# A change to a kernel

A Trainium2 kernel in Tile. Each change is traced through the code before it is run; then its result is given, and at the end why.

## The inputs

The reference program's inputs, by name, type and shape:

~~~text
x: float32 [16, 1024, 256]
adj: int32 [16, 1024, 1024]
L0_gnn_Wq: float32 [256, 256]
L0_gnn_bq: float32 [256]
L0_gnn_Wk: float32 [256, 256]
L0_gnn_bk: float32 [256]
L0_gnn_Wv: float32 [256, 256]
L0_gnn_bv: float32 [256]
L0_gnn_Wo: float32 [256, 256]
L0_gnn_bo: float32 [256]
L1_gnn_a_0: float32 [256, 1]
L1_gnn_a_1: float32 [256, 1]
L1_gnn_a_2: float32 [256, 1]
L1_gnn_a_3: float32 [256, 1]
~~~

## The kernel

This version passes the check below. Lines that stand in the diff are not repeated here, as marked.

~~~python
from contextlib import ExitStack
import concourse.bass as bass
import concourse.tile as tile
from concourse import mybir
from concourse.masks import make_identity
from concourse._compat import with_exitstack
F32 = mybir.dt.float32
F32R = mybir.dt.float32r
BF16 = mybir.dt.bfloat16
I32 = mybir.dt.int32
U16 = mybir.dt.uint16
AF = mybir.ActivationFunctionType
ALU = mybir.AluOpType
AX = mybir.AxisListType
P = 128
HEADS = 8
HD = 32
GROUP = 4
N_KINDS = 4
EPS = 1e-5
# ... lines 21 to 27 stand in the diff
    ctx: ExitStack,
    tc: tile.TileContext,
    x: bass.AP,
    adj: bass.AP,
    wq: bass.AP,
    bq: bass.AP,
    wk: bass.AP,
    bk: bass.AP,
    wv: bass.AP,
    bv: bass.AP,
    wo: bass.AP,
    bo: bass.AP,
    a_0: bass.AP,
    a_1: bass.AP,
    a_2: bass.AP,
    a_3: bass.AP,
    out: bass.AP,
):
    nc = tc.nc
    B, N, D = x.shape
    NT = N // P
# ... lines 49 to 69 stand in the diff
    with nc.allow_non_contiguous_dma(reason="a few hundred elements, once"):
        nc.sync.dma_start(out=bq_t, in_=bq.rearrange("(c p) -> p c", p=P))
        nc.sync.dma_start(out=bk_t, in_=bk.rearrange("(c p) -> p c", p=P))
        for k, a in enumerate((a_0, a_1, a_2, a_3)):
            nc.sync.dma_start(out=a_t[:, :, k], in_=a.rearrange("(c p) o -> p (c o)", p=P))
    bv_t = const.tile([P, D], F32, name="bv_t")
    bo_t = const.tile([P, D], F32, name="bo_t")
    nc.sync.dma_start(out=bv_t, in_=bv.partition_broadcast(P))
    nc.sync.dma_start(out=bo_t, in_=bo.partition_broadcast(P))
    def transposed_weight(w, name):
        rows = work.tile([P, NC, D], F32, tag="p", name=f"{name}_rows", bufs=4)
        nc.sync.dma_start(out=rows, in_=w.rearrange("(c p) f -> p c f", p=P))
        wt = const.tile([P, NC, D], F32, name=name)
        tr = ps_tr.tile([P, 4, P], F32, tag="tr", name=f"{name}_tr")
        for fc in range(NC):
            for oc in range(NC):
                nc.tensor.transpose(tr[:, fc * NC + oc, :], rows[:, oc, fc * P : (fc + 1) * P], ident)
        nc.vector.tensor_copy(wt.rearrange("p c f -> p (c f)"), tr.rearrange("p c f -> p (c f)"))
        return wt
    wqT = transposed_weight(wq, "wqT")
    wkT = transposed_weight(wk, "wkT")
    wvT = transposed_weight(wv, "wvT")
    woT = transposed_weight(wo, "woT")
    def norm_of(mv, n, tag):
        g = nc.gpsimd
        shape = [P, n]
        ve = small.tile(shape, F32, tag=f"ve{tag}")
        g.tensor_scalar(ve, mv[:, :, 1], EPS, None, ALU.add)
        half = small.tile(shape, F32, tag=f"half{tag}")
        g.tensor_scalar(half, ve, -0.5, None, ALU.mult)
        first = small.tile(shape, I32, tag=f"first{tag}")
        g.tensor_scalar(first, ve.bitcast(I32), -0.5, float(0x5F3759DF), ALU.mult, ALU.add)
        r = small.tile(shape, F32, tag=f"r{tag}")
        g.tensor_copy(r, first.bitcast(F32))
        for _ in range(3):
            sq = small.tile(shape, F32, tag=f"sq{tag}")
            g.tensor_tensor(sq, r, r, ALU.mult)
            g.tensor_tensor(sq, sq, half, ALU.mult)
            g.tensor_scalar(sq, sq, 1.5, None, ALU.add)
            g.tensor_tensor(r, r, sq, ALU.mult)
        shift = small.tile(shape, F32, tag=f"shift{tag}")
        g.tensor_tensor(shift, mv[:, :, 0], r, ALU.mult)
        g.tensor_scalar(shift, shift, -1.0, None, ALU.mult)
        return r, shift
    def stats_of(xt, mv):
        st = small.tile([P, nc.vector.BN_STATS_DIM], F32, tag="bnst")
        nc.vector.bn_stats(out=st, in_=xt)
        nc.vector.bn_aggr(out=mv, in_=st)
    qds, kds, vs, keysets = {}, {}, {}, {}
    class Piece:
# ... lines 120 to 125 stand in the diff
            if tag == "pT":
                return ptp.tile(shape, dtype, tag=tag, name=tag)
            return work.tile(shape, dtype, tag=tag, name=tag, bufs=4 if tag == "p" else bufs)
        def load(self):
            self.x = self.buffer(0, [P, self.n, D])
            nc.sync.dma_start(
                out=self.x, in_=x[self.b, self.cols, :].rearrange("(t p) d -> p t d", p=P)
            )
        def stats(self):
            mv = small.tile([P, self.n, nc.vector.BN_AGGR_DIM], F32, tag=f"mv0{self.n}")
            for t in range(self.n):
                stats_of(self.x[:, t, :], mv[:, t, :])
            self.norm = norm_of(mv, self.n, f"0{self.n}")
        def normed(self):
            r, shift = self.norm
            self.h = self.buffer(1, [P, self.n, D])
            for t in range(self.n):
                nc.scalar.activation(
                    self.h[:, t, :], self.x[:, t, :], AF.Relu,
                    bias=shift[:, t : t + 1], scale=r[:, t : t + 1],
                )
# ... lines 147 to 170 stand in the diff
                    lhsT=wT[:, fc, oc * P : (oc + 1) * P],
                    rhs=self.hT[:, fc, :],
# ... lines 173 to 183 stand in the diff
                lo, ps, bias[:, oc : oc + 1], hi.bitcast(F32), ALU.add, ALU.subtract
            )
# ... lines 186 to 196 stand in the diff
                vs[b] = graph.tile([P, NT, D], F32, tag="v", name=f"v_{b}")
            for t in range(self.n):
                ps = ps_acc.tile([P, D], F32, tag="acc", name="vproj")
                self.vproj = ps
                for fc in range(NC):
                    nc.tensor.matmul(
                        ps,
                        lhsT=self.hT[:, fc, t * P : (t + 1) * P],
                        rhs=wvT[:, fc, :],
                        start=(fc == 0),
                        stop=(fc == NC - 1),
                    )
                if self.n > 1:
                    self.biased(t)
        def biased(self, t=0):
# ... lines 212 to 222 stand in the diff
        def __init__(self, b, t):
            self.b, self.t = b, t
            self.rows = slice(t * P, (t + 1) * P)
            self.probs, self.turned = {}, {}
        def load_queries(self):
            self.qt = work.tile([P, HEADS, P], F32R, tag="qt")
            for twice in range(2):
                nc.sync.dma_start(
                    out=self.qt[twice * 2 * HD : (twice + 1) * 2 * HD].bitcast(F32),
                    in_=qds[self.b].rearrange("c r l d n -> (l d) (c r) n")[:, :, self.rows],
                )
        def load(self):
            self.adj = work.tile([P, N], I32, tag="adj")
            nc.sync.dma_start(out=self.adj, in_=adj[self.b, self.rows, :])
# ... lines 237 to 255 stand in the diff
                cols = slice(nh * HALF, (nh + 1) * HALF)
                nc.tensor.matmul(
                    self.ps[:, cols],
                    lhsT=self.qt[:, h, :],
                    rhs=keysets[self.b][h][:, cols],
                    start=True,
                    stop=True,
                )
        def softmax_max(self, h):
            p = work.tile([P, N], F32, tag="p", bufs=4)
            nmx = small.tile([P, 1], F32, tag="nmx")
            nc.vector.tensor_tensor_reduce(
                out=p, in0=self.ps, in1=self.neg, scale=-SCALE, scalar=FLOOR,
                op0=ALU.add, op1=ALU.min, accum_out=nmx,
            )
            self.probs[h] = (p, nmx)
        def softmax_exp(self, h):
            p, nmx = self.probs[h]
            nc.scalar.activation(p, p, AF.Exp, bias=nmx, scale=-1.0, accum_out=self.sums[:, h : h + 1])
        def turn(self, h, half):
# ... lines 276 to 308 stand in the diff
                nc.tensor.matmul(
# ... lines 310 to 318 stand in the diff
            stats_of(self.x1, mv[:, 0, :])
            self.norm = norm_of(mv, 1, "1")
            if self.t == 0:
# ... lines 322 to 327 stand in the diff
            )
        def turn_normed(self):
# ... lines 330 to 336 stand in the diff
            jj = half * 4 + j
            nc.tensor.transpose(tr[:, j, :], p[:, jj * P : (jj + 1) * P], ident)
        copy(pT[:, half * 4 : half * 4 + 4, :], tr)
    class Edges:
        def __init__(self, b, t):
            self.b, self.t = b, t
            self.rows = slice(t * P, (t + 1) * P)
        def load(self):
# ... lines 345 to 352 stand in the diff
                    self.ha[:, c], h1Ts[self.b][:, c, self.rows], a_t[:, c, 0:1], 0.0, ALU.mult, ALU.add
# ... lines 354 to 360 stand in the diff
                self.e = ps_e.tile([P, N], F32, tag="e", name="e")
            for c in range(NC):
                nc.tensor.matmul(
                    self.e[:, cols],
                    lhsT=self.ha[:, c, :],
                    rhs=h1Ts[self.b][:, c, cols],
                    start=(c == 0),
                    stop=(c == NC - 1),
                )
        def softmax_max(self):
            self.sel = work.tile([P, N], F32, tag="sel", bufs=1)
            top = small.tile([P, 1], F32, tag="top")
            nc.vector.tensor_tensor_reduce(
                out=self.sel, in0=self.e, in1=self.neg, scale=-1.0, scalar=3e38,
                op0=ALU.add, op1=ALU.min, accum_out=top,
            )
            self.nmx = small.tile([P, 1], F32, tag="nmx1")
            nc.vector.scalar_tensor_tensor(self.nmx, top, SLOPE, top, ALU.mult, ALU.min)
            nc.vector.scalar_tensor_tensor(self.sel, self.sel, SLOPE, self.sel, ALU.mult, ALU.min)
        def softmax_exp(self):
            self.total = small.tile([P, 1], F32, tag="total")
            nc.scalar.activation(
                self.sel, self.sel, AF.Exp, bias=self.nmx, scale=-1.0, accum_out=self.total
# ... lines 384 to 393 stand in the diff
            for j in range(half * NT // 2, (half + 1) * NT // 2):
                nc.tensor.matmul(
                    self.o, lhsT=self.pT[:, j, :], rhs=h1s[self.b][:, j, :],
                    start=(j == 0), stop=(j == NT - 1),
                )
        def store(self):
            rec = small.tile([P, 1], F32, tag="rec1")
            nc.vector.reciprocal(rec, self.total)
            ot = work.tile([P, D], F32, tag="ot")
            nc.vector.scalar_tensor_tensor(ot, self.o, rec, self.x1, ALU.mult, ALU.add)
            nc.sync.dma_start(out=out[self.b, self.rows, :], in_=ot)
    def layer_1_of_kinds(b):
        h1 = graph.tile([P, NT, D], F32, tag="h1", name=f"h1g_{b}")
        h1T = graph.tile([P, NC, N], F32, tag="h1T", name=f"h1Tg_{b}")
        for t in range(NT):
            rows = slice(t * P, (t + 1) * P)
            xt = work.tile([P, D], F32, tag="x1")
            nc.sync.dma_start(out=xt, in_=x1ds[b][rows, :])
            mv = small.tile([P, 1, nc.vector.BN_AGGR_DIM], F32, tag="mv1")
            stats_of(xt, mv[:, 0, :])
            r, shift = norm_of(mv, 1, "1")
            nc.scalar.activation(h1[:, t, :], xt, AF.Relu, bias=shift[:, 0:1], scale=r[:, 0:1])
            tr = ps_acc.tile([P, NC, P], F32, tag="acc", name="trn")
            for c in range(NC):
                nc.tensor.transpose(tr[:, c, :], h1[:, t, c * P : (c + 1) * P], ident)
            nc.scalar.copy(h1T[:, :, rows], tr)
        for t in range(NT):
            rows = slice(t * P, (t + 1) * P)
            at = work.tile([P, N], I32, tag="adj")
# ... lines 423 to 429 stand in the diff
            for k in range(N_KINDS):
                ha = work.tile([P, NC, P], F32, tag="ha")
                for c in range(NC):
                    nc.gpsimd.tensor_scalar(
                        ha[:, c], h1T[:, c, rows], a_t[:, c, k : k + 1], 0.0, ALU.mult, ALU.add
                    )
                is_k = work.tile([P, N], U16, tag="neg")
                nc.vector.tensor_scalar(is_k, code, float(k + 1), None, ALU.is_equal)
                e = ps_e.tile([P, N], F32, tag="e", name="eg")
                for nh in range(N // HALF):
                    cols = slice(nh * HALF, (nh + 1) * HALF)
                    for c in range(NC):
                        nc.tensor.matmul(
                            e[:, cols], lhsT=ha[:, c, :], rhs=h1T[:, c, cols],
                            start=(c == 0), stop=(c == NC - 1),
                        )
                nc.vector.copy_predicated(sel, is_k, e)
            nc.vector.scalar_tensor_tensor(sel, sel, SLOPE, sel, ALU.mult, ALU.max)
            nmx = small.tile([P, 1], F32, tag="nmx1")
            nc.vector.tensor_reduce(nmx, sel, AX.X, ALU.max, negate=True)
            total = small.tile([P, 1], F32, tag="total")
            nc.scalar.activation(sel, sel, AF.Exp, bias=nmx, scale=1.0, accum_out=total)
            pT = ptp.tile([P, NT, P], F32, tag="pT1", name="pT1g", bufs=1)
            for half in range(2):
                turn_half(sel, pT, half)
            o = ps_acc.tile([P, D], F32, tag="acc", name="og")
            for j in range(NT):
                nc.tensor.matmul(o, lhsT=pT[:, j, :], rhs=h1[:, j, :], start=(j == 0), stop=(j == NT - 1))
            rec = small.tile([P, 1], F32, tag="rec1")
            nc.vector.reciprocal(rec, total)
            ot = work.tile([P, D], F32, tag="ot")
            nc.vector.scalar_tensor_tensor(ot, o, rec, xt, ALU.mult, ALU.add)
            nc.sync.dma_start(out=out[b, rows, :], in_=ot)
    def attend_of(s):
        return Attend(*divmod(s, NT)) if 0 <= s < B * NT else None
    def edges_of(s):
        s -= LAG
        return Edges(*divmod(s, NT)) if 0 <= s < B * NT else None
    def piece_of(s):
        s += LEAD
        return Piece(*divmod(s, NT)) if s < B * NT else None
    with tc.manual_schedule():
        first = [Piece(0, 0, 4), Piece(0, 4, 4)]
        piece_was = Piece(1, 0)
        for piece in (*first, piece_was):
            piece.load()
        for piece in (*first, piece_was):
            piece.stats()
            piece.normed()
        for piece in first:
            piece.turn()
        for piece in first:
# ... lines 482 to 504 stand in the diff
                ending, eh = (now, h - 1) if h >= 1 else (was, HEADS - 1)
                turning, th = (now, h - 2) if h >= 2 else (was, HEADS + h - 2)
                if now:
# ... lines 508 to 616 stand in the diff
            skip_runtime_bounds_check_because="the result of a comparison is 0 or 1",
        )
    with tc.If(found(B) > 0):
        for b in range(B):
            with tc.If(found(b) > 0):
                layer_1_of_kinds(b)
_INS = [
    "x", "adj",
    "L0_gnn_Wq", "L0_gnn_bq", "L0_gnn_Wk", "L0_gnn_bk", "L0_gnn_Wv", "L0_gnn_bv", "L0_gnn_Wo", "L0_gnn_bo",
    "L1_gnn_a_0", "L1_gnn_a_1", "L1_gnn_a_2", "L1_gnn_a_3",
]
def kernel(**inputs):
    import numpy as np
    import concourse.bacc as bacc
    from concourse.bass_utils import run_bass_kernel_spmd
    nc = bacc.Bacc("TRN2", target_bir_lowering=False, num_devices=1)
    arrays, args = {}, []
    for name in _INS:
        a = np.ascontiguousarray(inputs[name])
        arrays[f"in_{name}"] = a
        args.append(nc.dram_tensor(f"in_{name}", a.shape, mybir.dt.from_np(a.dtype), kind="ExternalInput").ap())
    shape = inputs["x"].shape
    args.append(nc.dram_tensor("out_0", shape, F32, kind="ExternalOutput").ap())
    with tile.TileContext(nc) as tc:
        gnn_kernel(tc, *args)
    r = run_bass_kernel_spmd(nc, [arrays], core_ids=[0])
    return r.results[0]["out_0"]
~~~

## The check

Each version is built for the chip and then run in the instruction-level simulator with its race detector on. The run must end, and the outputs must be finite and agree with the reference within bounds. A version can fail by a data race, a semaphore race, a deadlock, NaN or inf, wrong values, a read of memory that it has not written, or a refusal by the build. The simulator fills memory that was never written with NaN and refuses most reads of bytes that still belong to an earlier tile. Tile gives a tile its slot at its first write; tiles of one tag take their slots in the order in which the code first writes them, while other ready work may be reordered; a deadlock over slots is found when the kernel is built. The race detector takes semaphore waits and drains, with what follows from them, as order. Queue order serves between TensorE's matmuls and transposes, except in the row-tile case below; on another engine it does not order a compute instruction's write after an earlier compute instruction's read, whatever the distance. It also counts as data races, when nothing orders them, two engines on one PSUM bank and 32-partition quadrant, reads included; two matmuls from different row tiles of one tiling mode into one bank and quadrant; and two Pool instructions in which different Q7 cores both read or both write the same 16 partitions, the cores being counted from each operand's start partition. A wait on an engine's compute instruction covers its earlier compute instructions. Most reads of SBUF or PSUM bytes last written under another tensor's name are refused, padding included.

## Change 1, to the kernel above

~~~diff
--- before.py
+++ after.py
@@ -21,7 +21,7 @@
 SLOPE = 0.2
 NEG_INF = -9000000000000000.0
 MASKED = -1e30
-KIND = 1
+BY_BLOCKS = (0, 2, 4, 6)
 FLOOR = 1e28
 @with_exitstack
 def gnn_kernel(
@@ -49,21 +49,24 @@
     NC = D // P
     SCALE = HD ** (-0.5)
     HALF = 512
+    NB = P // HD
     LAG = NT + 1
     LEAD = NT + 1
     const = ctx.enter_context(tc.tile_pool(name="const", bufs=1))
     graph = ctx.enter_context(tc.tile_pool(name="graph", bufs=2))
     keys = ctx.enter_context(tc.tile_pool(name="keys", bufs=1))
     work = ctx.enter_context(tc.tile_pool(name="work", bufs=2))
-    ptp = ctx.enter_context(tc.tile_pool(name="ptp", bufs=5))
+    ptp = ctx.enter_context(tc.tile_pool(name="ptp", bufs=8))
     dram = ctx.enter_context(tc.tile_pool(name="dram", bufs=2, space=bass.MemoryType.DRAM))
     small = ctx.enter_context(tc.tile_pool(name="small", bufs=4))
     ps_s = ctx.enter_context(tc.tile_pool(name="ps_s", bufs=1, space=bass.MemoryType.PSUM))
     ps_e = ctx.enter_context(tc.tile_pool(name="ps_e", bufs=1, space=bass.MemoryType.PSUM))
     ps_tr = ctx.enter_context(tc.tile_pool(name="ps_tr", bufs=2, space=bass.MemoryType.PSUM))
-    ps_acc = ctx.enter_context(tc.tile_pool(name="ps_acc", bufs=2, space=bass.MemoryType.PSUM))
+    ps_acc = ctx.enter_context(tc.tile_pool(name="ps_acc", bufs=4, space=bass.MemoryType.PSUM))
     ident = const.tile([P, P], F32, name="ident")
     make_identity(nc, ident)
+    less_half = const.tile([P, 1], F32, name="less_half")
+    nc.vector.memset(less_half, -0.5)
     bq_t = const.tile([P, NC], F32, name="bq_t")
     bk_t = const.tile([P, NC], F32, name="bk_t")
     a_t = const.tile([P, NC, N_KINDS], F32, name="a_t")
@@ -120,6 +123,7 @@
         def __init__(self, b, first, n=1):
             self.b, self.first, self.n = b, first, n
             self.cols = slice(first * P, (first + n) * P)
+            self.projected, self.halved = [], []
             self.tags = ("xin", "h0", "hT", "hi", "lo") if n == 1 else ("adj", "pT", "qt", "p", "p")
         def buffer(self, i, shape, dtype=F32, bufs=2):
             tag = self.tags[i]
@@ -147,24 +151,30 @@
         def turn(self):
             self.hT = self.buffer(2, [P, NC, self.n * P])
             for c in range(NC):
-                if c == 0 or self.n > 1:
-                    tr = ps_acc.tile([P, NC if self.n == 1 else self.n, P], F32, tag="acc", name="trn0")
+                if self.n > 1:
+                    tr = ps_tr.tile([P, self.n, P], F32, tag="tr", name="trn0")
+                elif c == 0:
+                    tr = ps_acc.tile([P, NC, P], F32, tag="acc", name="trn0")
                 for t in range(self.n):
                     nc.tensor.transpose(
                         tr[:, c if self.n == 1 else t, :], self.h[:, t, c * P : (c + 1) * P], ident
                     )
                 if self.n > 1:
                     nc.scalar.copy(self.hT[:, c, :], tr.rearrange("p t n -> p (t n)"))
-            if self.n == 1:
-                nc.scalar.copy(self.hT, tr)
+            self.h_ps = tr
+        def turned(self):
+            nc.scalar.copy(self.hT, self.h_ps)
         def project(self, which, oc):
             wT, bias = ((wkT, bk_t), (wqT, bq_t))[which]
             b, w = self.b, self.n * P
             if b not in kds:
-                kds[b] = dram.tile([NC, GROUP, 2, 2, HD, N], F32, tag="kd", name=f"kd_{b}")
+                kds[b] = dram.tile([NC, GROUP, 2, HD, N], F32, tag="kd", name=f"kd_{b}")
             if b not in qds and which == 1:
                 qds[b] = dram.tile([NC, GROUP, 2, HD, N], F32, tag="qd", name=f"qd_{b}")
-            ps = ps_acc.tile([P, w], F32, tag="acc", name="proj")
+            if self.n > 1:
+                ps = ps_tr.tile([P, w], F32, tag="tr", name="proj")
+            else:
+                ps = ps_acc.tile([P, w], F32, tag="acc", name="proj")
             for fc in range(NC):
                 nc.tensor.matmul(
                     ps,
@@ -173,11 +183,14 @@
                     start=(fc == 0),
                     stop=(fc == NC - 1),
                 )
-            hi = self.buffer(3, [P, w], F32R, 4)
+            self.projected.append((which, oc, ps, bias))
+        def high(self):
+            which, oc, ps, bias = self.projected.pop(0)
+            hi = self.buffer(3, [P, self.n * P], F32R, 4)
             nc.scalar.activation(hi, ps, AF.Identity, bias=bias[:, oc : oc + 1])
-            self.projected = (which, oc, ps, bias, hi)
+            self.halved.append((which, oc, ps, bias, hi))
         def split(self):
-            which, oc, ps, bias, hi = self.projected
+            which, oc, ps, bias, hi = self.halved.pop(0)
             b, w = self.b, self.n * P
             lo = self.buffer(4, [P, w], F32R, 4)
             nc.vector.scalar_tensor_tensor(
@@ -186,11 +199,8 @@
             for part, src in enumerate((hi, lo)):
                 rows = src.bitcast(F32)
                 queue = nc.scalar if self.n > 1 and part == 1 else nc.sync
-                if which == 0:
-                    for twice in range(2):
-                        queue.dma_start(out=kds[b][oc, :, part, twice, :, self.cols], in_=rows)
-                else:
-                    queue.dma_start(out=qds[b][oc, :, part, :, self.cols], in_=rows)
+                halves = (kds, qds)[which][b]
+                queue.dma_start(out=halves[oc, :, part, :, self.cols], in_=rows)
         def values(self):
             b = self.b
             if b not in vs:
@@ -212,11 +222,24 @@
             nc.vector.tensor_tensor(vs[self.b][:, self.first + t, :], self.vproj, bv_t, ALU.add)
     def load_key(b, h):
         kt = keys.tile([P, N], F32R, tag=f"k{h}", name=f"k{h}_{b}")
+        halves = kds[b][h // GROUP, h % GROUP]
         nc.sync.dma_start(
-            out=kt.bitcast(F32),
-            in_=kds[b][h // GROUP, h % GROUP].rearrange("l w d n -> (l w d) n"),
+            out=kt.bitcast(F32), in_=halves.unsqueeze(1).to_broadcast([2, 2, HD, N])
         )
         keysets.setdefault(b, {})[h] = kt
+    def blocks_of(p, inner="q"):
+        blocks = work.tile([P, NB, NT * HD], F32, tag="blocks")
+        order = "p b (j q) -> p b j q" if inner == "q" else "p b (q j) -> p b j q"
+        nc.vector.transpose(
+            blocks.rearrange(order, j=NT), p.rearrange("p (j k b) -> p b j k", j=NT, b=NB)
+        )
+        return blocks
+    def placed(blocks, pT):
+        for a in range(NB):
+            nc.sync.dma_start(
+                out=pT[:, a * NT * HD : (a + 1) * NT * HD], in_=blocks[a * HD : (a + 1) * HD]
+            )
+        return pT
     h1s, h1Ts, x1ds = {}, {}, {}
     kinds_seen = const.tile([P, B * NT], F32, name="kinds_seen")
     class Attend:
@@ -237,19 +260,16 @@
             self.xb = work.tile([P, D], F32, tag="xb")
             nc.sync.dma_start(out=self.xb, in_=x[self.b, self.rows, :])
         def mask(self):
-            code = work.tile([P, N], BF16, tag="code0", bufs=1)
-            nc.gpsimd.tensor_scalar(code, self.adj, 5.0, -1.0, ALU.min, ALU.max)
+            self.neg = work.tile([P, N], BF16, tag="neg")
+            nc.gpsimd.tensor_scalar(self.neg, self.adj, 0.0, MASKED, ALU.is_equal, ALU.mult)
             nc.gpsimd.tensor_tensor(self.xb, self.xb, bo_t, ALU.add)
-            self.code = code
+            self.sums = small.tile([P, HEADS], F32, tag="sums")
         def flag(self):
-            return kinds_seen[:, self.b * NT + self.t : self.b * NT + self.t + 1]
-        def mask_scores(self):
-            code = self.code
-            nc.vector.tensor_reduce(self.flag(), code, AX.X, ALU.max)
-            self.neg = work.tile([P, N], BF16, tag="neg")
-            nc.vector.tensor_scalar(self.neg, code, 0.0, MASKED, ALU.is_equal, ALU.mult)
-            self.sums = small.tile([P, HEADS], F32, tag="sums")
-            self.oT = work.tile([P, NC, P], F32, tag="oT")
+            i = self.b * NT + self.t
+            nc.scalar.activation(
+                self.adj.bitcast(F32), self.adj, AF.Square, bias=less_half,
+                accum_out=kinds_seen[:, i : i + 1],
+            )
         def scores(self, h):
             self.ps = ps_s.tile([P, N], F32, tag="s", name="s")
             for nh in range(N // HALF):
@@ -276,33 +296,42 @@
             if half == 0:
                 self.turned[h] = ptp.tile([P, NT, P], F32, tag="pT", name="pT")
             turn_half(self.probs[h][0], self.turned[h], half)
-        def reciprocals(self, g):
-            rec = small.tile([P, GROUP], F32, tag="rec")
-            nc.vector.tensor_scalar(rec, self.sums[:, g * GROUP : (g + 1) * GROUP], 1e-30, None, ALU.max)
+        def turn_blocks(self, h):
+            self.blocks = blocks_of(self.probs[h][0])
+        def place_blocks(self, h):
+            pT = placed(self.blocks, ptp.tile([P, N], F32, tag="pT", name="pT"))
+            self.turned[h] = pT.rearrange("p (a j q) -> p j a q", a=NB, j=NT)
+        def reciprocals(self):
+            rec = small.tile([P, HEADS], F32, tag="rec")
+            nc.vector.tensor_scalar(rec, self.sums, 1e-30, None, ALU.max)
             nc.vector.reciprocal(rec, rec)
-            self.wide = work.tile([P, GROUP, HD], F32, tag="wide", bufs=1)
-            nc.vector.tensor_copy(self.wide, rec.unsqueeze(2).to_broadcast([P, GROUP, HD]))
+            self.wide = work.tile([P, HEADS, HD], F32, tag="wide", bufs=1)
+            nc.gpsimd.tensor_copy(self.wide, rec.unsqueeze(2).to_broadcast([P, HEADS, HD]))
         def turn_reciprocals(self):
-            wide = self.wide
-            tr = ps_acc.tile([P, P], F32, tag="acc", name="trr")
-            nc.tensor.transpose(tr, wide.rearrange("p g d -> p (g d)"), ident)
-            self.recT = work.tile([P, P], F32, tag="recT", bufs=1)
-            nc.scalar.copy(self.recT, tr)
-        def combine(self, g):
-            heads = range(g * GROUP, (g + 1) * GROUP)
-            self.o = ps_acc.tile([P, P], F32, tag="acc", name="o")
-            for j in range(NT):
-                for h in heads:
-                    r = slice((h % GROUP) * HD, (h % GROUP + 1) * HD)
-                    nc.tensor.matmul(
-                        self.o[r, :],
-                        lhsT=vs[self.b][:, j, h * HD : (h + 1) * HD],
-                        rhs=self.turned[h][:, j, :],
-                        start=(j == 0),
-                        stop=(j == NT - 1),
-                    )
-        def combined(self, g):
-            nc.vector.tensor_tensor(self.oT[:, g, :], self.o, self.recT, ALU.mult)
+            self.rec_ps = ps_acc.tile([P, NC, P], F32, tag="acc", name="trr")
+            for g in range(NC):
+                heads = self.wide[:, g * GROUP : (g + 1) * GROUP, :]
+                nc.tensor.transpose(self.rec_ps[:, g, :], heads.rearrange("p g d -> p (g d)"), ident)
+        def turned_reciprocals(self):
+            self.recT = work.tile([P, NC, P], F32, tag="recT", bufs=1)
+            nc.scalar.copy(self.recT, self.rec_ps)
+        def combine(self):
+            self.o = ps_acc.tile([P, NC, P], F32, tag="acc", name="o")
+            for g in range(NC):
+                for j in range(NT):
+                    for r in range(GROUP):
+                        h = g * GROUP + r
+                        pT = self.turned[h]
+                        nc.tensor.matmul(
+                            self.o[r * HD : (r + 1) * HD, g, :],
+                            lhsT=vs[self.b][:, j, h * HD : (h + 1) * HD],
+                            rhs=pT[:, j],
+                            start=(j == 0),
+                            stop=(j == NT - 1),
+                        )
+        def combined(self):
+            self.oT = work.tile([P, NC, P], F32, tag="oT")
+            nc.vector.tensor_tensor(self.oT, self.o, self.recT, ALU.mult)
         def output(self):
             self.y = ps_acc.tile([P, D], F32, tag="acc", name="y")
             for g in range(NC):
@@ -310,9 +339,6 @@
                     self.y, lhsT=self.oT[:, g, :], rhs=woT[:, g, :], start=(g == 0), stop=(g == NC - 1)
                 )
         def residual(self):
-            if self.t == 0:
-                h1s[self.b] = graph.tile([P, NT, D], F32, tag="h1", name=f"h1_{self.b}")
-                h1Ts[self.b] = graph.tile([P, NC, N], F32, tag="h1T", name=f"h1T_{self.b}")
             self.x1 = work.tile([P, D], F32, tag="x1")
             nc.vector.tensor_tensor(self.x1, self.y, self.xb, ALU.add)
             mv = small.tile([P, 1, nc.vector.BN_AGGR_DIM], F32, tag="mv1")
@@ -322,6 +348,9 @@
                 x1ds[self.b] = dram.tile([N, D], F32, tag=f"x1d{self.b}", name=f"x1d_{self.b}", bufs=1)
             nc.sync.dma_start(out=x1ds[self.b][self.rows, :], in_=self.x1)
         def normed(self):
+            if self.t == 0:
+                h1s[self.b] = graph.tile([P, NT, D], F32, tag="h1", name=f"h1_{self.b}")
+                h1Ts[self.b] = graph.tile([P, NC, N], F32, tag="h1T", name=f"h1T_{self.b}")
             r, shift = self.norm
             nc.scalar.activation(
                 h1s[self.b][:, self.t, :], self.x1, AF.Relu, bias=shift[:, 0:1], scale=r[:, 0:1]
@@ -330,7 +359,9 @@
             tr = ps_acc.tile([P, NC, P], F32, tag="acc", name="trn")
             for c in range(NC):
                 nc.tensor.transpose(tr[:, c, :], h1s[self.b][:, self.t, c * P : (c + 1) * P], ident)
-            nc.scalar.copy(h1Ts[self.b][:, :, self.rows], tr)
+            self.h1_ps = tr
+        def turned_normed(self):
+            nc.scalar.copy(h1Ts[self.b][:, :, self.rows], self.h1_ps)
     def turn_half(p, pT, half, copy=nc.scalar.copy):
         tr = ps_tr.tile([P, 4, P], F32, tag="tr", name="trp")
         for j in range(4):
@@ -345,8 +376,6 @@
             self.adj = work.tile([P, N], I32, tag="adj")
             nc.sync.dma_start(out=self.adj, in_=adj[self.b, self.rows, :])
         def prepare(self):
-            self.code = work.tile([P, N], BF16, tag="code1", bufs=1)
-            nc.gpsimd.tensor_scalar(self.code, self.adj, 5.0, 0.0, ALU.min, ALU.max)
             self.ha = work.tile([P, NC, P], F32, tag="ha")
             for c in range(NC):
                 nc.gpsimd.tensor_scalar(
@@ -354,7 +383,7 @@
                 )
         def mask(self):
             self.neg = work.tile([P, N], BF16, tag="neg1", bufs=1)
-            nc.vector.tensor_scalar(self.neg, self.code, float(KIND), MASKED, ALU.not_equal, ALU.mult)
+            nc.gpsimd.tensor_scalar(self.neg, self.adj, 0.0, MASKED, ALU.is_equal, ALU.mult)
         def score(self, nh):
             cols = slice(nh * HALF, (nh + 1) * HALF)
             if nh == 0:
@@ -384,10 +413,11 @@
             )
             self.x1 = work.tile([P, D], F32, tag="x1b")
             nc.sync.dma_start(out=self.x1, in_=x1ds[self.b][self.rows, :])
-        def turn(self, half):
-            if half == 0:
-                self.pT = ptp.tile([P, NT, P], F32, tag="pT1", name="pT1", bufs=1)
-            turn_half(self.sel, self.pT, half, nc.vector.tensor_copy)
+        def turn_blocks(self):
+            self.blocks = blocks_of(self.sel, "j")
+        def place_blocks(self):
+            pT = placed(self.blocks, ptp.tile([P, N], F32, tag="pT1", name="pT1", bufs=1))
+            self.pT = pT.rearrange("p (n j) -> p j n", j=NT)
         def gather(self, half):
             if half == 0:
                 self.o = ps_e.tile([P, D], F32, tag="e", name="o1")
@@ -423,7 +453,7 @@
             nc.sync.dma_start(out=at, in_=adj[b, rows, :])
             xt = work.tile([P, D], F32, tag="x1b")
             nc.sync.dma_start(out=xt, in_=x1ds[b][rows, :])
-            code = work.tile([P, N], BF16, tag="code1", bufs=1)
+            code = work.tile([P, N], BF16, tag="neg1", bufs=1)
             nc.gpsimd.tensor_scalar(code, at, 5.0, 0.0, ALU.min, ALU.max)
             sel = work.tile([P, N], F32, tag="sel", bufs=1)
             nc.vector.memset(sel, NEG_INF)
@@ -482,23 +512,23 @@
             for which in range(2):
                 for oc in range(NC):
                     piece.project(which, oc)
+                    piece.high()
                     piece.split()
         for piece in first:
             piece.values()
-        now, edge, piece = attend_of(0), None, piece_of(0)
+        now, edge, edge_was, piece = attend_of(0), None, None, piece_of(0)
         now.load_queries()
         for h in range(HEADS):
             load_key(0, h)
         now.load()
         now.mask()
-        now.mask_scores()
         piece.load()
         piece_was.turn()
+        piece_was.turned()
         for oc in range(NC):
             piece_was.project(0, oc)
-            piece_was.split()
         was = None
-        for s in range(B * NT + LAG):
+        for s in range(B * NT + LAG + 1):
             b, t = divmod(s, NT)
             nxt, edge_nxt, piece_nxt = attend_of(s + 1), edges_of(s + 1), piece_of(s + 1)
             for h in range(HEADS):
@@ -508,109 +538,123 @@
                     now.scores(h)
                     if t == NT - 1 and b + 1 < B:
                         load_key(b + 1, h)
-                if h == 0 and piece_was and s > 0:
+                if h == 0 and piece_was:
+                    piece_was.high()
+                    piece_was.high()
                     piece_was.split()
-                if h in (1, 2) and piece_was:
+                if h == 1 and piece_was:
                     piece_was.split()
-                if h == 4 and piece_was:
+                if h == 1 and was:
+                    was.reciprocals()
+                if h == 3 and was:
+                    was.combined()
+                if h in (5, 6) and piece_was:
+                    piece_was.split()
+                if h == 6 and piece_was:
                     piece_was.biased()
-                if h == 6 and piece:
-                    piece.split()
-                if h == 1 and was:
-                    was.reciprocals(1)
-                if h == 3 and was:
-                    was.combined(1)
-                if h == 5 and now:
-                    now.reciprocals(0)
-                if h == 7 and now:
-                    now.combined(0)
+                if h == 7 and edge_was:
+                    edge_was.store()
                 if now:
                     now.softmax_max(h)
                 if ending:
                     ending.softmax_exp(eh)
-                if turning:
+                if turning and th in BY_BLOCKS:
+                    turning.turn_blocks(th)
+                elif turning:
                     turning.turn(th, 0)
-                if h < 2 and edge:
-                    edge.score(h)
-                if h == 2 and was:
-                    was.turn_reciprocals()
-                if h == 3 and was:
-                    was.output()
-                if h == 4 and edge:
-                    edge.turn(0)
-                if h == 5 and edge:
-                    edge.gather(0)
-                if h == 6 and now:
-                    now.turn_reciprocals()
-                if h == 7 and edge:
-                    edge.gather(1)
-                if turning:
                     turning.turn(th, 1)
-                if h < 2 and piece_was:
-                    piece_was.project(1, h)
-                if h == 2 and was:
-                    was.combine(1)
-                if h == 3 and piece_was:
-                    piece_was.values()
-                if h == 4 and edge:
-                    edge.turn(1)
-                if h == 4 and piece:
-                    piece.turn()
-                if h == 5 and piece:
-                    piece.project(0, 0)
-                if h == 6 and now:
-                    now.combine(0)
-                if h == 7 and was:
-                    was.turn_normed()
-                if h == 7 and piece:
-                    piece.project(0, 1)
-                if h == 0 and piece:
-                    piece.stats()
-                if h == 2 and edge:
-                    edge.softmax_max()
-                if h == 2 and piece:
-                    piece.normed()
-                if h == 3 and edge:
-                    edge.softmax_exp()
-                if h == 3 and was:
-                    was.residual()
-                if h == 6 and was:
-                    was.normed()
-                if h == 7 and edge:
-                    edge.store()
+                if h == 0:
+                    if edge:
+                        edge.score(0)
+                    if turning:
+                        turning.place_blocks(th)
                 if h == 1:
+                    if edge:
+                        edge.score(1)
+                    if piece:
+                        piece.stats()
                     if edge_nxt:
                         edge_nxt.load()
+                if h == 2:
+                    if was:
+                        was.turn_reciprocals()
+                        was.turned_reciprocals()
+                        was.combine()
+                    if edge:
+                        edge.softmax_max()
+                    if now:
+                        now.flag()
+                    if turning:
+                        turning.place_blocks(th)
+                if h == 3:
+                    if was:
+                        was.output()
+                        was.residual()
+                    if piece:
+                        piece.normed()
+                    if edge_nxt:
+                        edge_nxt.prepare()
+                        edge_nxt.mask()
                     if nxt:
                         nxt.load()
-                if h == 2:
+                if h == 4:
+                    if edge_was:
+                        edge_was.gather(0)
+                    if piece_was:
+                        piece_was.project(1, 0)
+                    if edge:
+                        edge.softmax_exp()
+                    if piece_was:
+                        piece_was.high()
+                    if turning:
+                        turning.place_blocks(th)
+                    if nxt:
+                        nxt.load_queries()
+                if h == 5:
+                    if piece_was:
+                        piece_was.project(1, 1)
+                        piece_was.high()
+                        piece_was.values()
+                    if nxt:
+                        nxt.mask()
                     if piece_nxt:
                         piece_nxt.load()
-                    if edge_nxt:
-                        edge_nxt.prepare()
-                if h == 4:
-                    if edge_nxt:
-                        edge_nxt.mask()
-                    if nxt:
-                        nxt.mask()
-                if h == 5 and nxt:
-                    nxt.load_queries()
-                if h == 6 and nxt:
-                    nxt.mask_scores()
+                if h == 6:
+                    if piece:
+                        piece.turn()
+                        piece.turned()
+                    if edge_was:
+                        edge_was.gather(1)
+                    if was:
+                        was.normed()
+                    if turning:
+                        turning.place_blocks(th)
+                if h == 7:
+                    if piece:
+                        piece.project(0, 0)
+                        piece.project(0, 1)
+                    if was:
+                        was.turn_normed()
+                        was.turned_normed()
+                    if edge:
+                        edge.turn_blocks()
+                        edge.place_blocks()
             was, now = now, nxt
-            edge = edge_nxt
+            edge_was, edge = edge, edge_nxt
             piece_was, piece = piece, piece_nxt
         seen = small.tile([P, B], F32, tag="seen", bufs=1)
         nc.vector.tensor_reduce(seen, kinds_seen.rearrange("p (b t) -> p b t", t=NT), AX.X, ALU.max)
-        seen_d = dram.tile([P, B], F32, tag="seen_d", name="seen_d", bufs=1)
-        nc.sync.dma_start(out=seen_d, in_=seen)
-        row = small.tile([1, P, B], F32, tag="row", bufs=1)
-        nc.sync.dma_start(out=row, in_=seen_d.rearrange("p b -> (p b)").unsqueeze(0))
+        turned = ps_tr.tile([B, P], F32, tag="tr", name="seenT")
+        nc.tensor.transpose(turned, seen, ident)
+        most = small.tile([B, 1], F32, tag="most", bufs=1)
+        nc.vector.tensor_reduce(most, turned, AX.X, ALU.max)
+        row = ps_tr.tile([1, B], F32, tag="tr", name="row")
+        nc.tensor.transpose(row, most, ident[:B, :B])
         top = small.tile([1, B + 1], F32, tag="tops", bufs=1)
-        nc.vector.tensor_reduce(top[:, :B], row.rearrange("o p b -> o b p"), AX.X, ALU.max)
+        nc.vector.tensor_copy(top[:, :B], row)
         nc.vector.tensor_reduce(top[:, B : B + 1], top[:, :B], AX.X, ALU.max)
         other = small.tile([1, B + 1], I32, tag="other", bufs=1)
-        nc.vector.tensor_scalar(other, top, KIND + 0.5, None, ALU.is_gt)
+        nc.vector.tensor_scalar(other, top, N / 4 + 1.0, None, ALU.is_gt)
     def found(i):
         return nc.values_load(
             other[0:1, i : i + 1], min_val=0, max_val=1,
~~~

### Trace

1. The diff in order.
- Constants: `KIND` goes; `BY_BLOCKS`, `NB = P // HD = 4` and `less_half` [P,1] arrive.
- Pools: `ptp` goes from 5 to 8 slots, `ps_acc` from 2 to 4.
- Piece: the four-row forms of `trn0` and `proj` move to tag "tr". Copies and halves move into `turned` and `high`, with the lists `projected` and `halved`. `kds` loses its repeated axis.
- `load_key` reads with a broadcast. `blocks_of` and `placed` are new, with tag "blocks".
- Attend: the mask comes straight from `adj`, the flag from a ScalarE Square, `reciprocals` and `combine` cover 8 heads, and `h1` is created in `normed`.
- Edges: the mask moves to Pool, and turning goes through blocks.
- Schedule: steps are reordered and `edge_was` is added, with one more trip.
- Tail: two TensorE transposes replace the DRAM round trip, with a new threshold.

2. Shapes. `turn_half` handles 4 blocks per half and there are two halves, so NT = 8 and N = 1024. `tr[:, fc * NC + oc, :]` in a tile of 4 gives NC = 2, and HEADS * HD gives D = 256. `Piece(0, 4, 4)` agrees with NT = 8.

3. Do the `kds` layout and the broadcast give the old key rows? The old rows ran (l, w, d) over 2·2·32 = 128. Now `halves` is [2,32,1024]; `unsqueeze(1)` and the broadcast give [2,2,32,1024], in the same order l, w, d. A repeated source is allowed in a DMA. Both parts are written by `split` under the same DRAM name. The values are unchanged.

4. Is the block turn right? `p.rearrange("p (j k b) -> p b j k")` takes column j·128 + k·4 + b. After 32×32 transposes, row a·32+k of `blocks`, at [b, j, q], holds query b... more exactly, it holds the partition block's query index q in 0..31, for partition a·32+q.

5. Step 4 mixed two letters, so it is redone. The input partition is a·32+q and the input column is j·128 + k·4 + b. Output partition a·32+k then holds [b, j, q]. `placed` copies the 32 partitions of group a, each with 1024 elements (b, j, q), into 256 columns of all 128 partitions. Source order (k, b) with 256 elements each becomes destination partition k·4+b. Its columns at a·256 hold (j, q), so `pT[:, j]` through "p (a j q) -> p j a q" gives queries a·32+q for key j·128+k·4+b. That is exactly the transposed matrix. For edges, "(q j)" gives columns a·256 + q·8 + j, and "p (n j) -> p j n" reads n = a·32+q. This closes as well. VectorE transposes in 32×32 blocks per the Trainium skill's VectorE page, as used here.

6. Does the flag separate the kinds? Square of (adj − 0.5) is 0.25 for 0 or 1, so a row of those sums to 256. A single 2 replaces 0.25 by 2.25 and gives 258. The threshold is N/4 + 1 = 257, and these sums are exact apart from the table's small error. The Square overwrites `adj` through a bitcast of the same tensor after the Pool mask has read it. Tile tracks that write after the read, so the wait exists.

7. Is `combine` sound about start flags? For g = 0 the four heads write quadrants 0 to 3, each with start at j = 0. Interleaving r touches different quadrants. Group g = 1 starts after all of g = 0 has stopped, and it clears only bits, not data. The finished g = 0 values stay.

8. Are the lists consumed in order? At h = 7 `project` appends (0,0) and (0,1). At the next h = 0 two `high` calls pop both and one `split` runs; h = 1 runs the second. At h = 4 and 5 the query halves follow, split at h = 5 and 6. The h = 5 split comes before the second `high`, but `halved` holds one entry then. For s = 0 the prologue's two projections fill the list. No pop meets an empty list.

9. Is `edge.pT` written before `gather`? `place_blocks` runs at h = 7, and `edge_was.gather(0)` at the next h = 4. Store at h = 7 precedes the following `turn_blocks`. The extra trip LAG + 1 drains the last edge. Tag "e" then receives the next `e` at h = 0 and `o1` at h = 4, after `softmax_max` at h = 2 has read `e`. The order is acyclic.

10. SBUF, roughly: constants 11 KiB, graph 48, keys 32, work about 74 including 8 for "blocks", ptp 8·4 + 4 = 36. That is about 201 KiB, with small tiles adding a few more. The usable figure on the SBUF page is about 208 KiB. In bytes the large parts are 11264 + 49152 + 32768 + 75776 + 36864 = 205824. About 30 small tags of 4 slots at 32 bytes add near 4000, giving about 209800 against about 212,800. It fits, narrowly.

11. PSUM, per partition. `ps_s` holds [P,1024] F32 = 4096 bytes, 2 banks. `ps_e` holds the same, 2 banks. `ps_tr` holds 2048 bytes times 2 slots, 2 banks. Before the change `ps_acc` had 2 slots whose largest tile was [P,4,P] = 2048 bytes, 2 banks, for a total of 8. The Trainium skill's PSUM page gives 8 banks of 2 KiB.

12. After it, `ps_acc` has 4 slots. The largest "acc" tile is now [P,NC,P] or [P,D], 1024 bytes. Does halving the size let four slots share two banks? In bytes, 4·1024 = 4096 would fit in the two remaining banks. Tile, however, pads a PSUM tile to one bank, and two live tiles never share a bank. Four slots are thus four banks, and the sum is 2 + 2 + 2 + 4 = 10 banks, 20 KiB against 16 KiB. No printed line merges or shrinks a pool: all four PSUM pools stay open in the same `ctx`.

13. If slots were instead packed two to a bank, ScalarE's `high` reading one acc slot beside TensorE writing its bank neighbour would need bank-level waits. The printed code names none, so packing would leave a race question in place of the space one.

14. Tail. The transposes of `seen` [128,2 or more] to [B,P] and of `most` [B,1] to [1,B] use written F32 tiles and a slice of `ident`. Both tr tiles are read by VectorE before reuse. This is legal.

15. Weighing. The layouts, flag, lists and SBUF hold. The one disagreement is the PSUM total, which any build meets before a run: 10 banks asked of 8 under per-tile padding. The forecast is a refusal for lack of PSUM space. The doubt is whether padding truly applies to each slot, since the move of wide tiles to "tr" was evidently made for 1 KiB slots.

Verdict before the run: the build refuses it (chance of passing: 40 in 100).

### Result

The version was refused by the build.

~~~text
ValueError: Not enough space for pool "ps_acc" with 8 kb per partition, max_allocated=0 in MemoryType.PSUM. There was 2 banks left
  Pool allocated at kernel.py:65
  line 685, in kernel: gnn_kernel(tc, *args)
~~~

## Trying a fix

Step 12 found this fault. The message's 8 kb per partition is `ps_acc` with `bufs=4`, four slots padded to one 2 KiB bank each, against the 2 banks left by `ps_s`, `ps_e` and `ps_tr`. A repair needs two slots and at most two live "acc" tiles.

~~~diff
--- before.py
+++ after.py
@@ -63,5 +63,5 @@
     ps_e = ctx.enter_context(tc.tile_pool(name="ps_e", bufs=1, space=bass.MemoryType.PSUM))
     ps_tr = ctx.enter_context(tc.tile_pool(name="ps_tr", bufs=2, space=bass.MemoryType.PSUM))
-    ps_acc = ctx.enter_context(tc.tile_pool(name="ps_acc", bufs=4, space=bass.MemoryType.PSUM))
+    ps_acc = ctx.enter_context(tc.tile_pool(name="ps_acc", bufs=2, space=bass.MemoryType.PSUM))
     ident = const.tile([P, P], F32, name="ident")
     make_identity(nc, ident)
@@ -537,10 +537,10 @@
                 if now:
                     now.scores(h)
-                    if t == NT - 1 and b + 1 < B:
-                        load_key(b + 1, h)
                 if h == 0 and piece_was:
                     piece_was.high()
                     piece_was.high()
                     piece_was.split()
+                if t == NT - 1 and b + 1 < B:
+                    load_key(b + 1, h)
                 if h == 1 and piece_was:
                     piece_was.split()
@@ -631,10 +631,10 @@
                         turning.place_blocks(th)
                 if h == 7:
+                    if was:
+                        was.turn_normed()
+                        was.turned_normed()
                     if piece:
                         piece.project(0, 0)
                         piece.project(0, 1)
-                    if was:
-                        was.turn_normed()
-                        was.turned_normed()
                     if edge:
                         edge.turn_blocks()
~~~

PSUM totals eight banks. With `turn_normed` before both `project` calls at `h == 7`, no "acc" tile is first written while two others await later readers. A hidden fault is mended too: in the trip with `t == NT - 1`, `load_key(b + 1, 0)` preceded the `split` that stores the last piece's first key half; it now follows. The untried block transpose remains the main risk, but a pass is more likely. Chance of passing: 72 in 100.

The patched version was refused by the build.

~~~text
ValueError: Unable to balance aps with more than 3 dims for APs k0_0_408 and kd_0_298 with shapes [128, 1, 1, 1024] and [2, 2, 32, 1024]; aps [[1024, 128], [1, 1], [1, 1], [1, 1024]] and [[32768, 2], [0, 2], [1024, 32], [1, 1024]]
  Generated at kernel.py:226
  line 684, in kernel: with tile.TileContext(nc) as tc:
~~~

### A second try, on top of the first

The first try's fault is gone: the space message for `ps_acc` no longer appears, and one that it hid now shows. At line 226 the DMA of `load_key` cannot balance `k0_0` with `kd_0`. `halves` is [2, HD, N]; `unsqueeze(1).to_broadcast([2, 2, HD, N])` makes steps 32768, 0, 1024 and 1. The zero step between 32768 and 1024 keeps the three outer dims from merging, so four dims remain against a limit of three. Before the change the repetition was stored in `kds`, and "l w d n -> (l w d) n" merged into 128 rows. Step 3 checked only the order of values. One repair is to read each half twice with fewer dims. Four plain copies of HD rows, in the order l, w, d, keep the smaller `kds` and need no split of a partition dim.

~~~diff
--- before.py
+++ after.py
@@ -224,7 +224,10 @@
         kt = keys.tile([P, N], F32R, tag=f"k{h}", name=f"k{h}_{b}")
         halves = kds[b][h // GROUP, h % GROUP]
-        nc.sync.dma_start(
-            out=kt.bitcast(F32), in_=halves.unsqueeze(1).to_broadcast([2, 2, HD, N])
-        )
+        for part in range(2):
+            for twice in range(2):
+                first_row = (part * 2 + twice) * HD
+                nc.sync.dma_start(
+                    out=kt[first_row : first_row + HD].bitcast(F32), in_=halves[part]
+                )
         keysets.setdefault(b, {})[h] = kt
     def blocks_of(p, inner="q"):
~~~

Each copy now pairs [32, 1024] with [32, 1024], and the four fill all 128 partitions of the key tile once, so this refusal should end. Each key costs four DMAs instead of one. `placed` pairs [128, 256] with [32, 1024], which three dims can express, but the build has not been seen to accept it. The four-dim block transpose is untried as well, so doubt remains. Chance of passing: 71 in 100.

The patched version passed the check.

The pass confirms the two-slot pool with the reordered `h == 7` block, and the four plain key copies; the patched version was not run on a chip. The patch cures the fault, giving up two "acc" slots and the single broadcast DMA. No run tested the `load_key` move alone. "A repair needs two slots" is too strong: four 1024-byte results fit in two banks if two of them share one tile, and `ps_acc` could hold three slots if `ps_tr` gave one up. "Step 3 checked only the order" is false: it also allowed the repeated source.

## Why change 1 failed

Two rules decide the case. The first is that a PSUM slot is padded to one bank, which comes from the framework; the bank count comes from the Trainium skill's PSUM page. Before the change `ps_acc` had 2 slots, and the four PSUM pools filled the 8 banks exactly. Moving the wide `trn0` and `proj` to tag "tr" halved the largest "acc" tile without halving what a slot takes.

The second rule came out once the pools fitted: the two access patterns of a DMA may have at most three dims once they are merged and balanced against each other, and neighbouring dims merge only where their steps form one regular run. A zero step breaks such a run. The stored `twice` axis used to protect `load_key`, because its rows were regular in DRAM. A broadcast names the same values in the same order, but it needs a dim of its own.

On a chip. The build refuses this version, so no program exists and nothing reaches a chip.

The trace in hindsight. The forecast of a refusal was right, and step 12 decided it. The message settles step 15's doubt about padding per slot.

Step 4's "holds query b" is false: b is part of the key column j·128 + k·4 + b, as step 5 puts right. Step 13's "packing would leave a race question" does not follow from code that names no waits: Tile generates them, and it serializes two engines on one bank within a tensor.

Step 15's "The one disagreement is the PSUM total" is false. Step 3 judged the broadcast by its order and by the rule that a source may repeat, and never counted its dims, where the second refusal lay. The trace also missed an order fault. In the trip with `t == NT - 1`, `piece_was` is the last piece of graph `b + 1`, and its first `split` at `h == 0` writes key columns that `load_key(b + 1, 0)`, placed before it, reads. Step 8 checked the order of the lists but not this read, and the first try moved it.

The SBUF terms of step 10 recount to 205824 bytes. The patched version leaves the SBUF pools alone and passed, so its "It fits" holds.

To carry over. When a change raises `bufs` on a PSUM pool, count whole banks per slot, however small the tiles, and add all open PSUM pools against 8; when it turns a stored repetition into a broadcast DMA, count the dims that remain after merging and balancing with the other side, as well as the order of the values.
